# A change to a kernel

A Trainium2 kernel in raw Bass. Each change is traced through the code before it is run; then its result is given, and at the end why.

## The inputs

From the reference program:

~~~python
kernel_name = 'mk_metaformer_d2_conv_nchw512_r4_7f288f'
~~~

The reference program's inputs, by name, type and shape:

~~~text
x: float32 [8, 128, 16, 16]
L0_conv_w_qkv: float32 [384, 128, 1, 1]
L0_conv_w_dw: float32 [384, 1, 5, 5]
L0_conv_w_pw: float32 [384, 8, 1, 1]
L0_conv_w_proj: float32 [128, 256, 1, 1]
L0_conv_bn_gamma: float32 [128]
L0_conv_bn_beta: float32 [128]
L0_conv_bn_mean: float32 [128]
L0_conv_bn_var: float32 [128]
L0_ffn_gate_w: float32 [8, 128]
L0_ffn_w1: float32 [8, 128, 512]
L0_ffn_b1: float32 [8, 512]
L0_ffn_w2: float32 [8, 512, 128]
L0_ffn_b2: float32 [8, 128]
L1_conv_wq: float32 [128, 128]
L1_conv_bq: float32 [128]
L1_conv_wk: float32 [128, 128]
L1_conv_bk: float32 [128]
L1_conv_wv: float32 [128, 128]
L1_conv_bv: float32 [128]
L1_conv_wo: float32 [128, 128]
L1_conv_bo: float32 [128]
L1_ffn_router_w: float32 [16, 128]
L1_ffn_gate_w: float32 [16, 128, 256]
L1_ffn_up_w: float32 [16, 128, 256]
L1_ffn_down_w: float32 [16, 256, 128]
~~~

## The kernel

This version passes the check below. Parts that the changes do not touch are left out, as marked.

~~~python
from contextlib import ExitStack
import concourse.bass as bass
from concourse import mybir
F32 = mybir.dt.float32
F16 = mybir.dt.float16
I32 = mybir.dt.int32
ALU = mybir.AluOpType
ACT = mybir.ActivationFunctionType
AX = mybir.AxisListType
C = 128
B, HW = 8, 16
S = HW * HW
T = B * S
CH = 512
NCH = T // CH
TT = T // 128
HD = 16
KS = 5
EDGE = KS // 2
G8 = 8
NG = 3 * C // G8
GT = C // G8
NH = C // HD
GU = 4
UPT = GT // GU
ORDER = (1, 2, 0)
UNITS = [(t, v) for t in ORDER for v in range(UPT)]
CWR = 3
STEPS = {3 * n + 1: (0, n) for n in range(B + 3)} | {4 * 2 * UPT + 6 + n: (1, n) for n in range(B + 1)}
MAPS_AHEAD = 4
# ... lines 31 to 33 left out
LN_C_EPS, LN_T_EPS, BN_EPS, DIV_EPS = 1e-6, 1e-5, 1e-5, 1e-15
W1_LOADS = 4
RING = 8
def block_count(experts):
    return (2 * T - experts) // 128 + experts
NB0, NB1 = block_count(E0), block_count(E1)
ATT_SCALE = float(C) ** -0.5
V_BANKS = (6, 7, 2, 3)
P_BANKS = (3, 6)
MASKED = -1e30
def metaformer(nc, x, w_qkv, w_dw, w_pw, w_proj, bn_gamma, bn_beta, bn_mean, bn_var,
# ... lines 45 to 48 left out
    tok_dram = [nc.dram_tensor(f"tok{r}", (T, C), F32, kind="Internal").ap() for r in range(2)]
    y_dram = [nc.dram_tensor(f"y{r}", (2 * T + NB * 128, C), F32, kind="Internal").ap()
              for r, NB in enumerate((NB0, NB1))]
    ctx = ExitStack()
    with ctx:
        def sb(name, shape, dt=F32, own=ctx):
            return own.enter_context(nc.sbuf_tensor(name, shape, dt))
        def sem(name):
            return ctx.enter_context(nc.semaphore(name))
        bank = [ctx.enter_context(nc.psum_tensor(f"bank{i}", [128, CH], F32)) for i in range(8)]
# ... lines 59 to 62 left out
        before = sb("before", [128, 128], F16)
# ... lines 64 to 70 left out
        act_scratch = sb("act_scratch", [128, 1])
        (W_Q, W_K, W_V, W_P0, W_P1, W_AQ, W_AK, W_AV, W_AO, W_SM) = range(10)
        wT = sb("wT", [128, 10, 128])
        SM = {n: i for i, n in enumerate(
            ["gamma", "beta", "mean", "var", "bq", "bk", "bv", "bo"])}
        ROUT0, ROUT1 = 8, 8 + E0
        B1ROW = ROUT1 + E1
        SMROWS = B1ROW + E0 * M0
        bn = sb("bn", [128, 4])
        def vec(name):
            return wT[:, W_SM, SM[name]:SM[name] + 1]
        xs = sb("xs", [128, T])
        xc = sb("xc", [128, T])
        xn = sb("xn", [128, T])
        ln_sq = sb("ln_sq", [128, T])
        ln_r = sb("ln_r", [128, 2, TT])
        ln_diag = sb("ln_diag", [128, 2, 4, 128])
        att = [xc, ln_sq]
        rt = [sb(f"rt{i}", [128, TT, E1]) for i in range(5)]
        chosen = sb("chosen", [128, TT, E1], F16)
# ... lines 91 to 93 left out
        SCAN = 8
# ... lines 95 to 106 left out
        cmap = sb("cmap", [128, 3, GT, HW * B], F32, conv_ctx)
        cw = sb("cw", [128, CWR, GU, KS, 128], F32, conv_ctx)
        conv_out = sb("conv_out", [128, 2, GU, HW * B], F32, conv_ctx)
        dw_band = sb("dw_band", [128, KS, NG, HW], F32, conv_ctx)
        pw_in = sb("pw_in", [128, G8, NG], F32, conv_ctx)
# ... lines 112 to 162 left out
        ln_cent, ln_sqd = sem("ln_cent"), sem("ln_sqd")
# ... lines 164 to 168 left out
        dw_rows_in = sem("dw_rows_in")
        map_in = [sem(f"map_in{u}") for u in range(len(UNITS))]
        band_mm, band_out = sem("band_mm"), sem("band_out")
        cw_built = [sem("cw_built_pool"), sem("cw_built_dve")]
        conv_mm, conv_copied = sem("conv_mm"), sem("conv_copied")
        conv_sent = [sem(f"conv_sent{i}") for i in range(2)]
        kv_turned, kv_copied, kv_mm, kv_masked = sem("kv_turned"), sem("kv_copied"), sem("kv_mm"), sem("kv_masked")
        nd_mm, den_step, att_div = sem("nd_mm"), sem("den_step"), sem("att_div")
        att_turned, att_out = sem("att_turned"), sem("att_out")
        proj_mm, x1_ready = sem("proj_mm"), sem("x1_ready")
        rt_mm, rt_chain, rt_diff, rt_exp = sem("rt_mm"), sem("rt_chain"), sem("rt_diff"), sem("rt_exp")
        rt_mask, rt_prefix, rt_place, rt_value = sem("rt_mask"), sem("rt_prefix"), sem("rt_place"), sem("rt_value")
        rt_blocks, rt_weights, rt_ended, rt_expert = (sem("rt_blocks"), sem("rt_weights"), sem("rt_ended"),
                                                      sem("rt_expert"))
        rt_inverse, rt_table = sem("rt_inverse"), sem("rt_table")
        rows_mm, rows_copied = sem("rows_mm"), sem("rows_copied")
        rows_out = [sem("rows_out0"), sem("rows_out1")]
        moe_w = [sem("moe_w0"), sem("moe_w1")]
        y_in = [sem(f"y_in{c}") for c in range(NCH)]
        y_weighed, y_added, y_turned, x_moe = sem("y_weighed"), sem("y_added"), sem("y_turned"), sem("x_moe")
        class Moe:
            def __init__(m, n):
                m.gathered = [sem(f"m{n}_gathered{i}") for i in range(RING)]
                m.scattered = [sem(f"m{n}_scattered{i}") for i in range(RING)]
                m.turned = sem(f"m{n}_turned")
                m.x_copied = sem(f"m{n}_x_copied")
                m.w = sem(f"m{n}_w")
                m.up = sem(f"m{n}_up")
                m.h_in = sem(f"m{n}_h_in")
                m.act = sem(f"m{n}_act")
                m.down = sem(f"m{n}_down")
                m.y = sem(f"m{n}_y")
        moe = [Moe(0), Moe(1)]
        sq_qk_mm, sq_qk_out, sq_v_mm, sq_v_out = sem("sq_qk_mm"), sem("sq_qk_out"), sem("sq_v_mm"), sem("sq_v_out")
        sq_s, sq_max, sq_nmax, sq_exp, sq_inv, sq_norm = (sem("sq_s"), sem("sq_max"), sem("sq_nmax"),
                                                          sem("sq_exp"), sem("sq_inv"), sem("sq_norm"))
        sq_turned, sq_copied, sq_mm, sq_out = sem("sq_turned"), sem("sq_copied"), sem("sq_mm"), sem("sq_out")
        wo_mm, x3_ready = sem("wo_mm"), sem("x3_ready")
        stored = sem("stored")
        block = ctx.enter_context(nc.Block())
        def nd_bank(i):
            return 6 + i % 2 if i < B else (6, 7, 0, 1)[(i - B) % 4]
        def conv_send(queue, u, i):
            t, v = UNITS[u]
            g = v * GU + i
            queue.dma_start(heads_agg[t][G8 * g:G8 * (g + 1), :, :, :].rearrange("p x y b -> p x (y b)"),
                            conv_out[:, u % 2, i, :]).then_inc(conv_sent[u % 2], 16)
        def build_weights(engine, u, i):
            t, v = UNITS[u]
            gt = v * GU + i
            g = (gt // 2) * 6 + 2 * t + gt % 2
            if u >= CWR:
                engine.wait_ge(conv_mm, u - CWR + 1)
            engine.tensor_tensor(
                cw[:, u % CWR, i, :, :].rearrange("p k (o x) -> p k o x", x=HW),
                pw_in[:, :, g].unsqueeze(1).unsqueeze(3).broadcast_to([128, KS, G8, HW]),
                dw_band[:, :, g, :].unsqueeze(2).broadcast_to([128, KS, G8, HW]),
                ALU.mult).then_inc(cw_built[i % 2], 1)
        def chunk(t, c, n=CH):
            return t[:, c * n:(c + 1) * n]
        @block.sync
        def _(sp):
            for c in range(NCH):
                sp.dma_start(xs[:, c * CH:(c + 1) * CH].rearrange("p (b s) -> p b s", b=2),
                             x_v[:, 2 * c:2 * c + 2, :]).then_inc(x_in[c], 16)
            def rows_store(r):
                for c in range(NCH):
                    sp.wait_ge(rows_copied, NCH * r + c + 1)
                    sp.dma_start(tok_dram[r][c * CH:(c + 1) * CH, :].rearrange("(t p) c -> p t c", p=128),
                                 chunk(ln_sq, c).rearrange("p (t c) -> p t c", c=C)).then_inc(rows_out[r], 16)
            def y_load(r, NB):
                for i in range(RING):
                    sp.wait_ge(moe[r].scattered[i], 16 * ((NB - i + RING - 1) // RING))
                for c in range(NCH):
                    for k, dst in enumerate((xc, ln_sq)):
                        sp.dma_start(chunk(dst, c).rearrange("p (t c) -> p t c", c=C),
                                     y_dram[r][k * T + c * CH:k * T + (c + 1) * CH, :]
                                     .rearrange("(t p) c -> p t c", p=128)).then_inc(y_in[c], 16)
            sp.dma_start(dw_raw[:, :, :, :], w_dw.rearrange("(g i) a h w -> g (i a) h w", i=G8)).then_inc(qkv_in, 16)
            sp.dma_start(pw_raw[:, :, :], w_pw.rearrange("(g o) i h w -> g o (i h w)", o=G8)).then_inc(qkv_in, 16)
            sp.dma_start(wraw[:, W_P0:W_P1 + 1, :], w_proj.rearrange("o (a i) h w -> o a (i h w)", a=2))\
                .then_inc(w_in, 16)
            for i, v in enumerate((bn_gamma, bn_beta, bn_mean, bn_var, bq, bk, bv, bo)):
                sp.dma_start(wraw[i:i + 1, W_SM, :], v.rearrange("(a n) -> a n", a=1)).then_inc(w_in, 16)
            sp.dma_start(wraw[ROUT0:ROUT0 + E0, W_SM, :], gate_w).then_inc(w_in, 16)
            sp.dma_start(wraw[ROUT1:ROUT1 + E1, W_SM, :], router_w).then_inc(w_in, 16)
            sp.dma_start(wraw[B1ROW:SMROWS, W_SM, :], b1.rearrange("e (k p) -> (e k) p", p=128)).then_inc(w_in, 16)
            for i, w in ((W_AQ, wq), (W_AK, wk), (W_AV, wv), (W_AO, wo)):
                sp.dma_start(wraw[:, i, :], w).then_inc(w_in, 16)
            for n in range(len(UNITS) + MAPS_AHEAD):
                if n < len(UNITS):
                    t, v = UNITS[n]
                    sp.wait_ge(head_a, NCH * (n // UPT + 1))
                    for g in range(v * GU, (v + 1) * GU):
                        sp.dma_start(cmap[:, t, g, :],
                                     heads_raw[t][G8 * g:G8 * (g + 1), :, :, :].rearrange("p x y b -> p x (y b)"))\
                            .then_inc(map_in[n], 16)
                if n >= MAPS_AHEAD:
                    sp.wait_ge(conv_copied, n - MAPS_AHEAD + 1)
                    for i in (1, 3):
                        conv_send(sp, n - MAPS_AHEAD, i)
            sp.wait_ge(conv_mm, len(UNITS))
            sp.dma_start(w_up0[:, :].rearrange("p (e f) -> p e f", e=E0), w1.rearrange("e c f -> c e f"))\
                .then_inc(moe_w[0], 16)
            sp.dma_start(w_down0[:, :].rearrange("p (e h) -> p e h", h=C), w2.rearrange("e (k p) h -> p (e k) h", p=128))\
                .then_inc(moe_w[0], 16)
            sp.wait_ge(x1_ready, NCH)
            sp.dma_start(b2_all[:, :], b2.rearrange("(a e) f -> a (e f)", a=1).broadcast_to([128, E0 * C]))\
                .then_inc(moe_w[0], 16)
            rows_store(0)
            w_up1_v = w_up1[:, :].rearrange("p (e g f) -> p e g f", e=E1, g=2)
            w_down1_v = w_down1[:, :].rearrange("p (e k h) -> p e k h", e=E1, k=2)
            for i in range(W1_LOADS):
                es = slice(i * E1 // W1_LOADS, (i + 1) * E1 // W1_LOADS)
                sp.wait_ge(moe[0].turned, 4 * i + 4)
                sp.dma_start(w_up1_v[:, es, 0, :], gate_ws[es].rearrange("e c f -> c e f")).then_inc(moe_w[1], 16)
                sp.dma_start(w_up1_v[:, es, 1, :], up_ws[es].rearrange("e c f -> c e f")).then_inc(moe_w[1], 16)
                sp.dma_start(w_down1_v[:, es, :, :], down_ws[es].rearrange("e (k p) h -> p e k h", p=128))\
                    .then_inc(moe_w[1], 16)
            y_load(0, NB0)
            rows_store(1)
            y_load(1, NB1)
            for c in range(NCH):
                sp.wait_ge(x_moe, NCH + c + 1)
                sp.dma_start(out_v[:, 2 * c:2 * c + 2, :],
                             xs[:, c * CH:(c + 1) * CH].rearrange("p (b s) -> p b s", b=2)).then_inc(stored, 16)
            sp.wait_ge(stored, 16 * NCH)
        NLOADS = 1 + 8 + 3 + 4
        @block.gpsimd
        def _(pool):
            pool.memset(ident[:, :], 0.0).then_inc(norm_consts, 1)
            pool.memset(center[:, :], -1.0 / C).then_inc(norm_consts, 1)
            pool.memset(mean_w[:, :], 1.0 / C).then_inc(norm_consts, 1)
            pool.memset(ones[:, :], 1.0).then_inc(norm_consts, 1)
            for i, v in enumerate((LN_C_EPS, LN_T_EPS, BN_EPS)):
                pool.memset(eps[:, i:i + 1], v).then_inc(norm_consts, 1)
            pool.wait_ge(norm_consts, 7)
            pool.affine_select(out=ident[:, :], in_=ident[:, :], compare_op=ALU.not_equal, fill=1.0,
# ... lines 307 to 341 left out
            def table(out, pattern, base, step):
                pool.iota(out, pattern, base=base, channel_multiplier=step,
                          allow_small_or_imprecise_dtypes=True).then_inc(tables, 1)
            table(iota[:, :], [[1, 128]], 0, 0)
            table(pair_id[:, 0, :], [[128, TT]], 1, 1)
# ... lines 347 to 353 left out
            pool.wait_ge(band_out, 9)
            for u in range(len(UNITS)):
                for i in (0, 2):
                    build_weights(pool, u, i)
            def pair_values(r, NB):
                pool.wait_ge(rt_blocks, r + 1)
                pool.tensor_tensor(block_val[:, :, 0:NB], block_hot[:, :, 0:NB],
                                   pair_id[:, :, :].rearrange("p k t -> p (k t)").unsqueeze(2)
                                   .broadcast_to([128, 2 * TT, NB]), ALU.mult).then_inc(rt_value, 1)
            def moe_pool(r, NB):
                m = moe[r]
                LAG = RING - 1
# ... lines 366 to 387 left out
        def _(act):
            def tile_rows(w):
                return w.rearrange("(h t d) k -> t h d k", t=3, d=HD)
            qkv_rows = tile_rows(w_qkv.rearrange("o i h w -> o (i h w)"))
            for t in ORDER:
                act.dma_start(wraw[:, W_Q + t, :], qkv_rows[t]).then_inc(qkv_in, 16)
            def load_table(func):
                act.activation(act_scratch[:, :], eps[:, 0:1], func)
            def ln_roots(n, e, between=None):
                load_table(ACT.Sqrt)
                for c in range(NCH):
                    act.wait_ge(ln_cent, NCH * n + c + 1)
                    act.activation(chunk(ln_sq, c), bank[c][:, :], ACT.Square).then_inc(ln_sqd, 1)
                if between:
                    between()
                for c in range(NCH):
                    act.wait_ge(ln_var, NCH * n + c + 1)
                    act.activation(ln_r[:, 0, 4 * c:4 * c + 4], bank[4 + c][:, 0:4], ACT.Sqrt,
                                   bias=eps[:, e:e + 1]).then_inc(ln_root, 1)
            act.wait_ge(norm_consts, 9)
            def turn_dw():
                act.wait_ge(qkv_in, 16 * 5)
                act.activation(dw_row[:, :, :, :].rearrange("g k i c -> g i k c"), dw_raw[:, :, :, :], ACT.Copy)\
                    .then_inc(dw_rows_in, 1)
            ln_roots(0, 0, turn_dw)
            def heads(n, t):
                for c in range(NCH):
                    act.wait_ge(qkv_mm, NCH * n + c + 1)
                    src = bank[c][:, :].rearrange("p (b y x) -> p b y x", b=2, y=HW)
                    def to(m):
                        return m[:, :, :, 2 * c:2 * c + 2].rearrange("p x y b -> p b y x")
                    if t == 0:
                        act.activation(to(q_relu), src, ACT.Relu).then_inc(q_relued, 1)
                    act.activation(to(heads_raw[t]), src, ACT.Copy).then_inc(head_a, 1)
            heads(0, ORDER[0])
            for k in range(9):
                act.wait_ge(band_mm, k + 1)
                if k < 8:
                    act.activation(dw_band[:, :, :, 2 * k:2 * k + 2].rearrange("p k g x -> p x (k g)"),
                                   bank[4 + k % 4][:, 0:2 * KS * NG].rearrange("p (x n) -> p x n", x=2),
                                   ACT.Copy).then_inc(band_out, 1)
                else:
                    act.activation(pw_in[:, :, :].rearrange("p o g -> p (o g)"), bank[4][:, 0:G8 * NG],
                                   ACT.Copy).then_inc(band_out, 1)
            for n in (1, 2):
                heads(n, ORDER[n])
            act.wait_ge(w_ready, 6)
            act.activation(bn[:, 0:1], vec("var"), ACT.Sqrt, bias=eps[:, 2:3]).then_inc(bn_step, 1)
            def kv_copy(h, b):
                i = h * B + b
                act.wait_ge(kv_turned, i + 1)
                if i >= 2:
                    act.wait_ge(kv_mm, i - 1)
                if i == 0:
                    act.wait_ge(kv_ones, 1)
                src = bank[2 + i % 2][:, :].rearrange("p (j q) -> p j q", j=4)
                act.activation(kvT[:, i % 2, 0:2, 0:128], src[:, 0:2, :], ACT.Relu)
                act.activation(kvT[:, i % 2, 2:4, 0:128], src[:, 2:4, :], ACT.Copy).then_inc(kv_copied, 1)
            def att_copy(h, b):
                i = h * B + b
                act.wait_ge(att_turned, i + 1)
                act.activation(att[h][:, b * S:(b + 1) * S].rearrange("p (y x) -> p x y", x=HW),
                               bank[4 + (i + 1) % 2][:, S:2 * S].rearrange("p (x y) -> p x y", x=HW),
                               ACT.Copy).then_inc(att_out, 1)
            for s in range(GU * len(UNITS)):
                if s in STEPS:
                    h, n = STEPS[s]
                    if n < B:
                        kv_copy(h, n)
                    if h == 0 and n >= 3:
                        att_copy(0, n - 3)
                if s % GU == GU - 1:
                    u = s // GU
                    act.wait_ge(conv_mm, u + 1)
                    if u >= 2:
                        act.wait_ge(conv_sent[u % 2], 16 * GU * (u // 2))
                    act.activation(conv_out[:, u % 2, :, :], bank[u % 2][:, :].rearrange("p (g n) -> p g n", g=GU),
                                   ACT.Relu if UNITS[u][0] == 0 else ACT.Copy).then_inc(conv_copied, 1)
                    act.wait_ge(conv_copied, u + 1)
                    for i in (0, 2):
                        conv_send(act, u, i)
            for b in range(B):
                att_copy(1, b)
            def router_exp(r):
                act.wait_ge(rt_diff, r + 1)
                act.activation(rv[:, 3, :], rv[:, 2, :], ACT.Exp).then_inc(rt_exp, 1)
            def token_rows(r):
                for c in range(NCH):
                    act.wait_ge(rows_mm, NCH * r + c + 1)
                    act.activation(chunk(ln_sq, c), bank[4 + c][:, :], ACT.Copy).then_inc(rows_copied, 1)
            def moe_act(r, NB):
                m = moe[r]
                load_table((ACT.Gelu_apprx_tanh, ACT.Silu)[r])
                for n in range(NB + 1):
# ... lines 482 to 486 left out
                    if n >= 1:
                        j = n - 1
                        if r == 0:
# ... lines 490 to 492 left out
                            act.activation(h_cols[:, j % 2, :], h_in[:, j % 2, :], ACT.Gelu_apprx_tanh)\
                                .then_inc(m.act, 1)
                        else:
                            act.wait_ge(m.up, j + 1)
                            if j >= 2:
# ... lines 498 to 500 left out
            def weigh_first(r):
                act.wait_ge(rt_weights, r + 1)
                for i in range(TT):
                    if i % 4 == 0:
                        act.wait_ge(y_in[i // 4], 32 * (r + 1))
                    act.activation(xc[:, i * 128:(i + 1) * 128], xc[:, i * 128:(i + 1) * 128], ACT.Copy,
                                   scale=pair_w[:, 0, i:i + 1]).then_inc(y_weighed, 1)
# ... lines 508 to 514 left out
            for c in range(NCH):
                for j, (dst, b) in enumerate(((sq_q, "bq"), (sq_k, "bk"))):
                    act.wait_ge(sq_qk_mm, 2 * c + j + 1)
                    act.activation(chunk(dst, c), bank[4 * j + c % 2][:, :], ACT.Identity,
                                   bias=vec(b)).then_inc(sq_qk_out, 1)
            for i in range(B + 2):
# ... lines 521 to 545 left out
        def _(dve):
            def ln_scale(n, between=None):
                for c in range(NCH):
                    dve.wait_ge(ln_sqd, NCH * n + c + 1)
                    dve.tensor_copy(chunk(xc, c), bank[c][:, :]).then_inc(ln_kept, 1)
                for c in range(NCH + 1):
                    if c == 2 and between:
# ... lines 553 to 565 left out
                    if c >= 1:
                        g = NCH * n + c - 1
                        dve.wait_ge(ln_spread, g + 1)
                        dve.tensor_tensor(chunk(xn, c - 1), chunk(xc, c - 1), bank[3 + c][:, :], ALU.mult)\
                            .then_inc(ln_out, 1)
            dve.wait_ge(norm_consts, 9)
            def conv_weights():
                dve.wait_ge(w_turned, 1)
                dve.tensor_copy(wT[:, W_Q:W_V + 1, :], bank[0][:, 0:3 * 128].rearrange("p (j q) -> p j q", q=128))\
                    .then_inc(w_ready, 1)
                dve.wait_ge(dw_zero, 1)
                dve.tensor_copy(dw_t[0:G8 * KS, :, :].rearrange("p k g -> p (k g)"), bank[1][0:G8 * KS, 0:KS * NG])\
                    .then_inc(w_ready, 1)
                dve.tensor_copy(pw_t[:, :, :].rearrange("p o g -> p (o g)"), bank[2][0:G8, 0:G8 * NG])\
                    .then_inc(w_ready, 1)
            ln_scale(0, conv_weights)
            dve.wait_ge(w_turned, 2)
            dve.tensor_copy(wT[:, W_P0:W_P0 + 4, :], bank[6][:, :].rearrange("p (j q) -> p j q", q=128))\
                .then_inc(w_ready, 1)
            dve.tensor_copy(wT[:, W_AV:W_AO + 1, :], bank[7][:, 0:2 * 128].rearrange("p (j q) -> p j q", q=128))\
                .then_inc(w_ready, 1)
            dve.tensor_copy(wT[:, W_SM, 0:SMROWS], bank[7][:, 256:256 + SMROWS]).then_inc(w_ready, 1)
            def mask(h, b):
                i = h * B + b
                dve.wait_ge(kv_mm, i + 1)
                if h == 1:
                    dve.wait_ge(nd_mm, b + 1)
                kv = bank[4 + i % 2]
                dve.tensor_tensor(kvm[:, b, 0:128], kv[:, 0:128], blk16[:, :], ALU.mult)
                dve.tensor_scalar(kvm[:, b, 128:128 + NH], blk16[:, 0:128:HD], kv[:, 128:129], None,
                                  ALU.mult).then_inc(kv_masked, 1)
            def divide(h, b):
                i = h * B + b
                nd = bank[nd_bank(i)][:, 0:2 * (128 + NH)].rearrange("p (j n) -> p j n", j=2)
                d0, d1 = den[:, i % 2, 0, :, :], den[:, i % 2, 1, :, :]
                dve.wait_ge(nd_mm, i + 1)
                dve.tensor_scalar(d0, nd[:, :, 128:128 + NH], DIV_EPS, None, ALU.add).then_inc(den_step, 1)
                dve.wait_ge(den_step, 2 * i + 1)
                dve.reciprocal(d1, d0).then_inc(den_step, 1)
                dve.wait_ge(den_step, 2 * i + 2)
                if i >= 2:
                    dve.wait_ge(att_turned, i - 1)
                dve.tensor_tensor(att_rows[:, i % 2, :, :].rearrange("p j (h d) -> p j h d", d=HD),
                                  nd[:, :, 0:128].rearrange("p j (h d) -> p j h d", d=HD),
                                  d1.unsqueeze(3).broadcast_to([128, 2, NH, HD]), ALU.mult)\
                    .then_inc(att_div, 1)
            dve.wait_ge(band_out, 9)
            for u in range(CWR - 1):
                for i in (1, 3):
                    build_weights(dve, u, i)
            dve.wait_ge(att_consts, 3)
            for s in range(GU * len(UNITS)):
                if s % 2 == 1 and s // GU + CWR - 1 < len(UNITS):
                    build_weights(dve, s // GU + CWR - 1, s % GU)
                if s in STEPS:
                    h, n = STEPS[s]
                    if 0 <= n - 1 < B:
                        mask(h, n - 1)
                    if h == 0 and 0 <= n - 2 < B:
                        divide(0, n - 2)
            dve.wait_ge(bn_step, 1)
            dve.reciprocal(bn[:, 1:2], bn[:, 0:1]).then_inc(bn_step, 1)
            dve.wait_ge(bn_step, 2)
            dve.tensor_tensor(bn[:, 2:3], vec("gamma"), bn[:, 1:2], ALU.mult).then_inc(bn_step, 1)
            dve.wait_ge(bn_step, 3)
            dve.tensor_tensor(bn[:, 3:4], vec("mean"), bn[:, 2:3], ALU.mult).then_inc(bn_step, 1)
            dve.wait_ge(bn_step, 4)
            dve.tensor_tensor(bn[:, 3:4], vec("beta"), bn[:, 3:4], ALU.subtract).then_inc(bn_step, 1)
            dve.wait_ge(bn_step, 5)
            dve.tensor_scalar(xs[:, :], xs[:, :], bn[:, 3:4], None, ALU.add).then_inc(bn_step, 1)
            for n in range(B + 4):
                if n >= 5 and n % 2 == 1:
                    c = (n - 5) // 2
                    dve.wait_ge(proj_mm, c + 1)
                    if c == 0:
                        dve.wait_ge(bn_step, 6)
                    dve.scalar_tensor_tensor(out=chunk(xs, c), in0=bank[2 + c % 2][:, :], scalar=bn[:, 2:3],
                                             in1=chunk(xs, c), op0=ALU.mult, op1=ALU.add).then_inc(x1_ready, 1)
                if n < B:
                    divide(1, n)
            n_rt = [0]
            def step(ins):
                n_rt[0] += 1
                ins.then_inc(rt_chain, 1)
                dve.wait_ge(rt_chain, n_rt[0])
            def router(r, E, NB):
                l2, eq, oh1, oh2, sc = (t[:, :, 0:E] for t in rt)
                lg = bank[0][:, 0:TT * E].rearrange("p (t e) -> p t e", e=E)
                m1, m2, d, ex = (rv[:, i, :] for i in range(4))
                mx, sm = rv[:, 4, :], rv[:, 5, :]
                def per_e(v):
                    return v.unsqueeze(2).broadcast_to([128, TT, E])
                rk = rank[:, 0:E].unsqueeze(1).broadcast_to([128, TT, E])
                dve.wait_ge(rt_mm, NCH * (r + 1))
                if r == 0:
                    dve.wait_ge(tables, 12 + E1)
                for src, top, oh in ((lg, m1, oh1), (l2, m2, oh2)):
                    step(dve.tensor_reduce(top, src, AX.X, ALU.max))
                    step(dve.tensor_tensor(eq, src, per_e(top), ALU.is_equal))
                    step(dve.tensor_tensor(sc, eq, rk, ALU.mult))
                    step(dve.tensor_reduce(mx, sc, AX.X, ALU.max))
                    step(dve.tensor_tensor(oh, sc, per_e(mx), ALU.is_equal))
                    if oh is oh1:
                        step(dve.scalar_tensor_tensor(out=l2, in0=oh1, scalar=MASKED, in1=lg,
                                                      op0=ALU.mult, op1=ALU.add))
                dve.tensor_tensor(chosen[:, :, 0:E], oh1, oh2, ALU.add).then_inc(rt_mask, 1)
                dve.tensor_tensor(d, m2, m1, ALU.subtract).then_inc(rt_diff, 1)
                dve.wait_ge(rt_prefix, r + 1)
                prefix = bank[1][:, 0:TT * E].rearrange("p (t e) -> p t e", e=E)
                total = bank[1][:, TT * E:2 * TT * E].rearrange("p (t e) -> p t e", e=E)
                a, b = (t[:, :, 0:E] for t in tsum)
                step(dve.tensor_copy(a[:, SCAN:, :], total))
# ... lines 678 to 705 left out
                def pairs(t, n):
                    return t.rearrange("p k t -> p (k t)").unsqueeze(2).broadcast_to([128, 2 * TT, n])
                def along(n):
                    return iota[:, 0:n].unsqueeze(1).broadcast_to([128, 2 * TT, n])
                dve.tensor_tensor(block_hot[:, :, 0:NB], along(NB), pairs(place[:, 1, :, :], NB), ALU.is_equal)\
                    .then_inc(rt_blocks, 1)
# ... lines 712 to 736 left out
            def moe_vector(r, E, NB, w_up):
                m = moe[r]
                UP = (F0, 2 * F1)[r]
                dve.wait_ge(moe_w[r], 16 * (3, 3 * W1_LOADS)[r])
                e = {}
                for n in range(NB + 3):
# ... lines 743 to 748 left out
                    if 0 <= n - 1 < NB:
                        j = n - 1
                        if r == 0:
# ... lines 752 to 754 left out
                            dve.tensor_tensor(h_in[:, j % 2, :].rearrange("p (k s) -> p k s", k=M0),
                                              bank[2 + j % 2][:, :].rearrange("p (k s) -> p k s", k=M0),
                                              wT[:, W_SM, bass.ds(e[j] * M0 + B1ROW, M0)].unsqueeze(2)
                                              .broadcast_to([128, M0, 128]), ALU.add).then_inc(m.h_in, 1)
                        else:
                            dve.wait_ge(m.act, j + 1)
                            if j >= 2:
# ... lines 762 to 764 left out
                    if n >= 3:
# ... lines 766 to 770 left out
                        if r == 0:
                            ins = dve.tensor_tensor(y_rows[:, j % RING, :], bank[6 + j % 2][:, 0:C],
                                                    b2_all[:, bass.ds(ej * C, C)], ALU.add)
                        else:
                            ins = dve.tensor_copy(y_rows[:, j % RING, :], bank[6 + j % 2][:, 0:C])
                        ins.then_inc(m.y, 1)
            def moe_sum(r):
                dve.wait_ge(rt_weights, r + 1)
                for c in range(NCH + 1):
                    for i in range(4 * c, min(4 * c + 4, TT)):
                        rows = slice(i * 128, (i + 1) * 128)
                        dve.wait_ge(y_weighed, TT * r + i + 1)
                        dve.scalar_tensor_tensor(out=xc[:, rows], in0=ln_sq[:, rows], scalar=pair_w[:, 1, i:i + 1],
                                                 in1=xc[:, rows], op0=ALU.mult, op1=ALU.add).then_inc(y_added, 1)
                    if c >= 1:
                        dve.wait_ge(y_turned, NCH * r + c)
                        dve.tensor_tensor(chunk(xs, c - 1), chunk(xs, c - 1), bank[c - 1][:, :], ALU.add)\
                            .then_inc(x_moe, 1)
            ln_scale(1)
# ... lines 790 to 797 left out
            for i in range(B + 6):
# ... lines 799 to 818 left out
                if i >= 7 and i % 2 == 1:
                    c = (i - 7) // 2
                    dve.wait_ge(wo_mm, c + 1)
                    dve.scalar_tensor_tensor(out=chunk(xs, c), in0=bank[7][:, :], scalar=vec("bo"),
                                             in1=chunk(xs, c), op0=ALU.add, op1=ALU.add).then_inc(x3_ready, 1)
            ln_scale(3)
            router(1, E1, NB1)
# ... lines 826 to 828 left out
        def _(pe):
            pe.wait_ge(norm_consts, 9)
            def keep_clock(b, n):
                for _ in range(n):
                    pe.matmul(bank[b][:, :], ident[:, :], ones[:, :].unsqueeze(1).broadcast_to([128, 4, 128]),
                              start=True, stop=True)
            def layer_norm(n, ready, before=None, between=None, after=None):
                for c in range(NCH + 1):
                    if before and c < NCH:
                        before(c)
                    if c >= 1:
                        pe.wait_ge(*ready(c - 1))
                        pe.matmul(bank[c - 1][:, :], center[:, :], chunk(xs, c - 1), start=True, stop=True)\
                            .then_inc(ln_cent, 1)
                LAG = 2
                for s in range(NCH + LAG + 1):
                    if s < NCH:
                        pe.wait_ge(ln_sqd, NCH * n + s + 1)
                        for i in range(4):
                            mm = pe.matmul(bank[4 + s][:, i:i + 1], ln_sq[:, (4 * s + i) * 128:(4 * s + i + 1) * 128],
                                           mean_w[:, :], start=True, stop=True)
                        mm.then_inc(ln_var, 1)
                    if s == 2 and between:
# ... lines 852 to 855 left out
                    if 0 <= c < NCH:
                        pe.wait_ge(ln_inv, 2 * (NCH * n + c) + 2)
                        pe.matmul(bank[4 + c][:, :], ones[:, :],
                                  ln_diag[:, c % 2, :, :].rearrange("p j q -> p (j q)"),
                                  start=True, stop=True).then_inc(ln_spread, 1)
                    if after and 0 <= c - 1:
                        pe.wait_ge(ln_out, NCH * n + c)
                        after(c - 1)
            def turn_weights():
                pe.wait_ge(qkv_in, 16 * 5)
                pe.wait_ge(ln_kept, 3)
                pe.wait_ge(dw_rows_in, 1)
                for i in range(3):
                    pe.transpose(bank[0][:, i * 128:(i + 1) * 128], wraw[:, W_Q + i, :], ident[:, :])
                for k in range(KS):
                    pe.transpose(bank[1][0:G8 * KS, k * NG:(k + 1) * NG],
                                 dw_row[:, k, :, :].rearrange("g i c -> g (i c)"), ident[0:NG, 0:NG])
                for o in range(G8):
                    mm = pe.transpose(bank[2][0:G8, o * NG:(o + 1) * NG], pw_raw[:, o, :], ident[0:NG, 0:NG])
                mm.then_inc(w_turned, 1)
            def head(n, c):
                if n == 0:
                    pe.wait_ge(w_ready, 3)
                else:
                    pe.wait_ge(head_a, NCH * (n - 1) + c + 1)
                pe.matmul(bank[c][:, :], wT[:, W_Q + ORDER[n], :], chunk(xn, c), start=True, stop=True)\
                    .then_inc(qkv_mm, 1)
            layer_norm(0, lambda c: (x_in[c], 16), between=turn_weights, after=lambda c: head(0, c))
            pe.wait_ge(consts, 6)
            for k in range(8):
                if k >= 4:
                    pe.wait_ge(band_out, k - 3)
                for j in range(2):
                    x = 2 * k + j
                    mm = pe.matmul(bank[4 + k % 4][:, j * KS * NG:(j + 1) * KS * NG],
                                   band[:, x, :, :].rearrange("p i x -> p (i x)"),
                                   dw_t[:, :, :].rearrange("p k g -> p (k g)"), start=True, stop=True)
                mm.then_inc(band_mm, 1)
            pe.wait_ge(band_out, 5)
            pe.matmul(bank[4][:, 0:G8 * NG], spread[:, :, :].rearrange("p i x -> p (i x)"),
                      pw_t[:, :, :].rearrange("p o g -> p (o g)"), start=True, stop=True).then_inc(band_mm, 1)
            for n in (1, 2):
                for c in range(NCH):
                    head(n, c)
            pe.wait_ge(w_in, 16 * NLOADS)
            pe.wait_ge(band_out, 9)
            for i in range(6):
                pe.transpose(bank[6 + i // 4][:, (i % 4) * 128:(i % 4 + 1) * 128], wraw[:, W_P0 + i, :], ident[:, :])
            pe.transpose(bank[7][:, 256:256 + SMROWS], wraw[0:SMROWS, W_SM, :], ident[0:SMROWS, 0:SMROWS])\
                .then_inc(w_turned, 1)
            def turn_kv(h, b):
                i = h * B + b
                if i >= 2:
                    pe.wait_ge(kv_copied, i - 1)
                for j in range(4):
                    kv = (heads_raw, heads_agg)[h][1 + j // 2]
                    mm = pe.transpose(bank[2 + i % 2][:, j * 128:(j + 1) * 128],
                                      kv[:, (j % 2) * 8:(j % 2) * 8 + 8, :, b], ident[:, :])
                mm.then_inc(kv_turned, 1)
            def kv_product(h, b):
                i = h * B + b
                pe.wait_ge(kv_copied, i + 1)
                if i >= 2:
                    pe.wait_ge(kv_masked, i - 1)
                if i >= 3:
                    pe.wait_ge(att_out, min(i - 2, B))
                for j in range(2):
                    mm = pe.matmul(bank[4 + i % 2][:, 0:129], kvT[:, i % 2, j, 0:128],
                                   kvT[:, i % 2, 2 + j, 0:129], start=(j == 0), stop=(j == 1))
                mm.then_inc(kv_mm, 1)
            def num_den(h, b):
                i = h * B + b
                pe.wait_ge(kv_masked, i + 1)
                if i in (B + 2, B + 3):
                    pe.wait_ge(conv_copied, len(UNITS))
                elif i >= 2:
                    pe.wait_ge(att_div, i - 1 if i < B + 2 else i - 3)
                n = 128 + NH
                for j in range(2):
                    mm = pe.matmul(bank[nd_bank(i)][:, j * n:(j + 1) * n],
                                   (q_relu, heads_agg[0])[h][:, 8 * j:8 * j + 8, :, b], kvm[:, b, :],
                                   start=True, stop=True)
                mm.then_inc(nd_mm, 1)
            def turn_rows(h, b):
                i = h * B + b
                pe.wait_ge(att_div, i + 1)
                pe.wait_ge(kv_masked, min(i + 2, (h + 1) * B))
                if i >= 2:
                    pe.wait_ge(att_out, i - 1)
                for j in range(2):
                    mm = pe.transpose(bank[4 + (i + 1) % 2][:, S + j * 128:S + (j + 1) * 128],
                                      att_rows[:, i % 2, j, :], ident[:, :])
                mm.then_inc(att_turned, 1)
            stages = (turn_kv, kv_product, num_den, turn_rows)
            pe.wait_ge(head_a, 3 * NCH)
            pe.wait_ge(q_relued, NCH)
            pe.wait_ge(w_ready, 6)
            for s in range(GU * len(UNITS)):
                if s in STEPS:
                    h, n = STEPS[s]
                    if (h, n) == (1, 0):
                        for i in range(2):
                            pe.wait_ge(conv_sent[i], 16 * GU * UPT)
                    for lag, stage in enumerate(stages[0:4 if h == 0 else 2]):
                        if 0 <= n - lag < B:
                            stage(h, n - lag)
                u, i = s // GU, s % GU
                t, v = UNITS[u]
                if i == 0:
                    pe.wait_ge(map_in[u], 16 * GU)
                    if u >= 2:
                        pe.wait_ge(conv_copied, u - 1)
                pe.wait_ge(cw_built[i % 2], 2 * u + i // 2 + 1)
                for k in (2, 1, 3, 0, 4):
                    y0, y1 = max(0, EDGE - k), min(HW, HW + EDGE - k)
                    mm = pe.matmul(bank[u % 2][:, i * 128 + y0 * B:i * 128 + y1 * B], cw[:, u % CWR, i, k, :],
                                   cmap[:, t, v * GU + i, (y0 + k - EDGE) * B:(y1 + k - EDGE) * B],
                                   start=(k == EDGE), stop=(k == 4))
                if i == GU - 1:
                    mm.then_inc(conv_mm, 1)
            for i in range(2):
                pe.wait_ge(conv_sent[i], 16 * GU * len(UNITS) // 2)
            for n in range(B + 3):
                if n < B:
                    num_den(1, n)
                if 2 <= n < B + 2:
                    turn_rows(1, n - 2)
                if n >= 4 and n % 2 == 0:
                    c = (n - 4) // 2
                    pe.wait_ge(att_out, B + 2 * c + 2)
                    if c >= 2:
                        pe.wait_ge(x1_ready, c - 1)
                    for h in range(2):
                        mm = pe.matmul(bank[2 + c % 2][:, :], wT[:, W_P0 + h, :], chunk(att[h], c),
                                       start=(h == 0), stop=(h == 1))
                    mm.then_inc(proj_mm, 1)
            def logits(E, row):
                def product(c):
                    for i in range(4 * c, 4 * c + 4):
                        mm = pe.matmul(bank[0][:, i * E:(i + 1) * E], xn[:, i * 128:(i + 1) * 128],
                                       wT[:, W_SM, row:row + E], start=True, stop=True)
                    mm.then_inc(rt_mm, 1)
                return product
            def token_rows():
                for c in range(NCH):
                    for i in range(4):
                        mm = pe.transpose(bank[4 + c][:, i * 128:(i + 1) * 128],
                                          xn[:, (4 * c + i) * 128:(4 * c + i + 1) * 128], ident[:, :])
                    mm.then_inc(rows_mm, 1)
            def slots(r, E, NB):
                n = TT * E
                pe.wait_ge(rt_mask, r + 1)
                mask = chosen[:, :, 0:E]
                pe.matmul(bank[1][:, 0:n].rearrange("p (t e) -> p t e", e=E), before[:, :], mask,
                          start=True, stop=True)
                pe.matmul(bank[1][:, n:2 * n].rearrange("p (t e) -> p t e", e=E), ones16[:, :], mask,
                          start=True, stop=True).then_inc(rt_prefix, 1)
                pe.wait_ge(rt_ended, r + 1)
                pe.transpose(bank[0][0:1, 0:128], ended[:, 0:1], ident[:, :]).then_inc(rt_expert, 1)
                pe.wait_ge(rt_blocks, r + 1)
                keep_clock(3, 2)
                pe.wait_ge(rt_value, r + 1)
                for i in range(2 * TT):
                    if i % TT == 0:
                        pe.wait_ge(rt_place, 2 * r + i // TT + 1)
                    mm = pe.matmul(bank[2][:, 0:NB], place_hot[:, i, :], block_val[:, i, 0:NB],
                                   start=(i == 0), stop=(i == 2 * TT - 1))
                mm.then_inc(rt_inverse, 1)
                keep_clock(3, 2)
            def moe_tensor(r, E, NB, w_down):
                m = moe[r]
                K = (M0, 2)[r]
                UP = (F0, 2 * F1)[r]
# ... lines 1029 to 1031 left out
                for n in range(NB + 3):
# ... lines 1033 to 1037 left out
                    if 0 <= n - 1 < NB:
# ... lines 1039 to 1043 left out
                        for i in range(UP // 128):
                            mm = pe.matmul(bank[2 + j % 2][:, i * 128:(i + 1) * 128],
                                           w_block[:, j % 3, i * 128:(i + 1) * 128], x_cols[:, j % 2, :],
                                           start=True, stop=True)
                        mm.then_inc(m.up, 1)
                    if n >= 3:
# ... lines 1050 to 1059 left out
            def y_columns(r):
                def turn(c):
                    if c == 0 and r == 0:
                        pe.wait_ge(y_in[0], 32)
                        keep_clock(7, 2)
                    pe.wait_ge(y_added, TT * r + 4 * c + 4)
                    for i in range(4):
                        mm = pe.transpose(bank[c][:, i * 128:(i + 1) * 128],
                                          xc[:, (4 * c + i) * 128:(4 * c + i + 1) * 128], ident[:, :])
                    mm.then_inc(y_turned, 1)
                return turn
            layer_norm(1, lambda c: (x1_ready, c + 1), after=logits(E0, ROUT0))
            token_rows()
            slots(0, E0, NB0)
            moe_tensor(0, E0, NB0, w_down0)
            def queries_keys(c):
                for j in range(2):
                    if c >= 2:
                        pe.wait_ge(sq_qk_out, 2 * (c - 2) + j + 1)
                    pe.matmul(bank[4 * j + c % 2][:, :], wT[:, W_AQ + j, :], chunk(xn, c),
                              start=True, stop=True).then_inc(sq_qk_mm, 1)
            layer_norm(2, lambda c: (x_moe, c + 1), before=y_columns(0), after=queries_keys)
            for g in range(4):
                for j in range(4):
                    i = 4 * g + j
                    mm = pe.matmul(bank[V_BANKS[g]][:, j * 128:(j + 1) * 128], xn[:, i * 128:(i + 1) * 128],
                                   wT[:, W_AV, :], start=True, stop=True)
                mm.then_inc(sq_v_mm, 1)
            def scores(b):
                if b == 0:
                    pe.wait_ge(sq_qk_out, 2 * NCH)
                if b == 2:
                    pe.wait_ge(sq_v_out, 4)
                if b >= 3:
                    pe.wait_ge(sq_exp, 2 * (b - 2))
                for j in range(2):
                    mm = pe.matmul(bank[b % 3][:, j * S:(j + 1) * S],
                                   sq_q[:, b * S + j * 128:b * S + (j + 1) * 128],
                                   sq_k[:, b * S:(b + 1) * S], start=True, stop=True)
                mm.then_inc(sq_s, 1)
            def turn_p(b):
                pe.wait_ge(sq_norm, 2 * (b + 1))
                if b >= 2:
                    pe.wait_ge(sq_copied, b - 1)
                for j in range(2):
                    for m in range(2):
                        mm = pe.transpose(bank[P_BANKS[b % 2]][:, m * S + j * 128:m * S + (j + 1) * 128],
                                          sq_pn[:, b % 2, j, m * 128:(m + 1) * 128], ident[:, :])
                mm.then_inc(sq_turned, 1)
            def weigh_v(b):
                pe.wait_ge(sq_copied, b + 1)
                if b == 0:
                    pe.wait_ge(sq_v_out, 4)
                if b >= 2:
                    pe.wait_ge(sq_out, b - 1)
                for m in range(2):
                    mm = pe.matmul(bank[4 + b % 2][:, 0:S], sq_vT[:, 2 * b + m, :], sq_pT[:, b % 2, m, :],
                                   start=(m == 0), stop=(m == 1))
                mm.then_inc(sq_mm, 1)
            for i in range(B + 5):
# ... lines 1120 to 1125 left out
                if i >= 6 and i % 2 == 0:
                    c = (i - 6) // 2
                    pe.wait_ge(sq_out, 2 * c + 2)
                    if c >= 1:
                        pe.wait_ge(x3_ready, c)
                    pe.matmul(bank[7][:, :], wT[:, W_AO, :],
                              sq_o[:, 2 * c:2 * c + 2, :].rearrange("p b s -> p (b s)"), start=True, stop=True)\
                        .then_inc(wo_mm, 1)
            layer_norm(3, lambda c: (x3_ready, c + 1), after=logits(E1, ROUT1))
# ... lines 1135 to 1139 left out
_INS = ['x', 'L0_conv_w_qkv', 'L0_conv_w_dw', 'L0_conv_w_pw', 'L0_conv_w_proj', 'L0_conv_bn_gamma',
# ... lines 1141 to 1144 left out
def kernel(**inputs):
# ... lines 1146 to 1151 left out
    for name in _INS:
        a = _np.ascontiguousarray(inputs[name])
        arrays[f"in_{name}_dram"] = a
        args.append(nc.dram_tensor(f"in_{name}_dram", a.shape, _mybir.dt.from_np(a.dtype), kind="ExternalInput").ap())
    args.append(nc.dram_tensor("out_dram", (B, C, HW, HW), F32, kind="ExternalOutput").ap())
    metaformer(nc, *args)
    r = _run(nc, [arrays], core_ids=[0])
    return r.results[0]["out_dram"]
~~~

## The check

Each version is built for the chip and then run in the instruction-level simulator with its race detector on. The run must end, and the outputs must be finite and agree with the reference within bounds. A version can fail by a data race, a semaphore race, a deadlock, NaN or inf, wrong values, a read of memory that it has not written, or a refusal by the build. The simulator fills memory that was never written with NaN and refuses most reads of bytes that still belong to an earlier tile.

## Change 1, to the kernel above

~~~diff
--- before.py
+++ after.py
@@ -207,7 +207,9 @@
         stored = sem("stored")
         block = ctx.enter_context(nc.Block())
         def nd_bank(i):
-            return 6 + i % 2 if i < B else (6, 7, 0, 1)[(i - B) % 4]
+            return 6 + i % 2 if i < B else (6, 7, 1)[(i - B) % 3]
+        def proj_bank(c):
+            return (2, 3, 0, 2)[c]
         def conv_send(queue, u, i):
             t, v = UNITS[u]
             g = v * GU + i
@@ -268,6 +270,8 @@
                     for i in (1, 3):
                         conv_send(sp, n - MAPS_AHEAD, i)
             sp.wait_ge(conv_mm, len(UNITS))
+            for i in range(2):
+                sp.wait_ge(conv_sent[i], 16 * GU * len(UNITS) // 2)
             sp.dma_start(w_up0[:, :].rearrange("p (e f) -> p e f", e=E0), w1.rearrange("e c f -> c e f"))\
                 .then_inc(moe_w[0], 16)
             sp.dma_start(w_down0[:, :].rearrange("p (e h) -> p e h", h=C), w2.rearrange("e (k p) h -> p (e k) h", p=128))\
@@ -639,7 +643,7 @@
                     dve.wait_ge(proj_mm, c + 1)
                     if c == 0:
                         dve.wait_ge(bn_step, 6)
-                    dve.scalar_tensor_tensor(out=chunk(xs, c), in0=bank[2 + c % 2][:, :], scalar=bn[:, 2:3],
+                    dve.scalar_tensor_tensor(out=chunk(xs, c), in0=bank[proj_bank(c)][:, :], scalar=bn[:, 2:3],
                                              in1=chunk(xs, c), op0=ALU.mult, op1=ALU.add).then_inc(x1_ready, 1)
                 if n < B:
                     divide(1, n)
@@ -926,10 +930,10 @@
             def num_den(h, b):
                 i = h * B + b
                 pe.wait_ge(kv_masked, i + 1)
-                if i in (B + 2, B + 3):
+                if i == B + 2:
                     pe.wait_ge(conv_copied, len(UNITS))
                 elif i >= 2:
-                    pe.wait_ge(att_div, i - 1 if i < B + 2 else i - 3)
+                    pe.wait_ge(att_div, i - 1 if i < B + 2 else i - 2)
                 n = 128 + NH
                 for j in range(2):
                     mm = pe.matmul(bank[nd_bank(i)][:, j * n:(j + 1) * n],
@@ -973,6 +977,11 @@
                                    start=(k == EDGE), stop=(k == 4))
                 if i == GU - 1:
                     mm.then_inc(conv_mm, 1)
+            pe.wait_ge(att_out, B)
+            pe.wait_ge(kv_copied, 2 * B)
+            pe.wait_ge(conv_copied, len(UNITS) - 1)
+            for c in range(3):
+                pe.matmul(bank[proj_bank(c)][:, :], wT[:, W_P0, :], chunk(att[0], c), start=True, stop=False)
             for i in range(2):
                 pe.wait_ge(conv_sent[i], 16 * GU * len(UNITS) // 2)
             for n in range(B + 3):
@@ -983,12 +992,11 @@
                 if n >= 4 and n % 2 == 0:
                     c = (n - 4) // 2
                     pe.wait_ge(att_out, B + 2 * c + 2)
-                    if c >= 2:
-                        pe.wait_ge(x1_ready, c - 1)
-                    for h in range(2):
-                        mm = pe.matmul(bank[2 + c % 2][:, :], wT[:, W_P0 + h, :], chunk(att[h], c),
-                                       start=(h == 0), stop=(h == 1))
-                    mm.then_inc(proj_mm, 1)
+                    if c == 3:
+                        pe.wait_ge(x1_ready, 1)
+                        pe.matmul(bank[proj_bank(c)][:, :], wT[:, W_P0, :], chunk(att[0], c), start=True, stop=False)
+                    pe.matmul(bank[proj_bank(c)][:, :], wT[:, W_P1, :], chunk(att[1], c), start=False, stop=True)\
+                        .then_inc(proj_mm, 1)
             def logits(E, row):
                 def product(c):
                     for i in range(4 * c, 4 * c + 4):
~~~

### Trace

1. The diff, hunk by hunk.
- Hunk 1: `nd_bank` for i ≥ B cycles over (6, 7, 1) instead of (6, 7, 0, 1); new `proj_bank(c)` = (2, 3, 0, 2).
- Hunk 2: SP waits `conv_sent[0]`, `conv_sent[1]` ≥ 16·4·12//2 = 384 before the `w_up0` load.
- Hunk 3: the DVE projection epilogue reads `bank[proj_bank(c)]`.
- Hunk 4: `num_den` waits: `conv_copied` only at i = 10; `att_div` ≥ i − 2 from i = 11.
- Hunk 5: after the conv loop, PE waits `att_out` ≥ 8, `kv_copied` ≥ 16, `conv_copied` ≥ 11, then opens groups in banks 2, 3, 0 from `att[0]`.
- Hunk 6: the later loop closes each group with `att[1]`; c = 3 opens its own after `x1_ready` ≥ 1; the wait `x1_ready, c - 1` is removed.

2. Constants. GT = 16, UPT = 4, len(UNITS) = 12, s runs 0..47, NCH = 4. STEPS for h = 0: s = 1, 4, …, 31 (n = 0..10). For h = 1: s = 38 + n, so 38..46 (n = 0..8). Unit u writes `bank[u % 2]`: unit 10 bank 0, unit 11 bank 1.

3. The new `nd_bank` ring. i = 8..15 gives banks 6, 7, 1, 6, 7, 1, 6, 7. Does each write wait for the previous reader of its bank? The last read in `divide` is the `tensor_tensor` carrying `att_div`, which reaches i + 1 after divide i.
- i = 8, bank 6: previous user i = 6, needs 7; waits i − 1 = 7.
- i = 9, bank 7: previous user i = 7, needs 8; waits 8.
- i = 10, bank 1: previous reader is the ACT copy of unit 11; waits `conv_copied` ≥ 12.
- i = 11, bank 6: previous user i = 8, needs 9; waits i − 2 = 9.
- i = 13, bank 1: previous i = 10, needs 11; waits 11.
- i = 15, bank 7: previous i = 12, needs 13; waits 13.
The earlier `d0` read is ordered before that increment through `den_step`. `divide` calls the same `nd_bank`, so writer and reader agree.

4. Early matmuls, the input. `att[0]` is `xc`, written by `att_copy(0, n - 3)` for n = 3..10, b = 0..7, each incrementing `att_out`. The wait for 8 covers all of them; h = 1 copies come only after the conv loop and depend on later PE work, so 8 is met only by the h = 0 copies. `wT[:, W_P0, :]` is covered by `pe.wait_ge(w_ready, 6)`. Operands are fp32 SBUF, output 512 fp32 columns, one bank: legal.

5. Early matmuls, the banks.
- Banks 2 and 3 were last written by `turn_kv` i = 14, 15 and read by `kv_copy`. `kv_copied` ≥ 16 follows the Copy of i = 15. The Relu read before it carries no increment. The Trainium skill, PSUM page, calls the ScalarE queue strict FIFO, and the existing `turn_kv` wait relies on the same increment for the same pair; the new wait adds no new kind of dependence, though completion of the Relu is inferred from the later instruction.
- Bank 0 was last read by the copy of unit 10, which takes `conv_copied` to 11. The wait is 11. Unit 11's copy may still run, on bank 1, a different bank.
Both close on the hunk 5 waits.

6. Do the open groups survive? The Trainium skill, PSUM page, states that a `first_mm` matmul clears the written-bits of its own bank only, and that a later matmul without it adds where bits are set. Between opening and closing, PE writes: `num_den` to banks 6, 7, 1; `turn_rows` to banks 4, 5. None touches 2, 3 or 0 except c = 3. Order: c = 0 closes at n = 4, c = 1 at n = 6, c = 2 at n = 8, c = 3 opens in bank 2 at n = 10, after c = 0 closed. No ACT or DVE write lands in those banks. Each chunk sums W_P0·att[0] then W_P1·att[1], as before.

7. The removed wait. It guarded reuse of banks 2 and 3. Now c = 2 has bank 0 alone; c = 3 reuses bank 2 after `x1_ready` ≥ 1, the increment on the DVE read of chunk 0 from `proj_bank(0)` = 2. DVE reads c after `proj_mm` ≥ c + 1, attached to the closing matmul; matmuls complete in program order per the TensorE page of the Trainium skill. Did the old `x1_ready` ≥ 2 at c = 3 cover anything later? `layer_norm(1)` writes `bank[c - 1]` after `x1_ready` ≥ c.
- Bank 0 after `x1_ready` ≥ 1. New: bank 0 now holds projection chunk 2, read by DVE in the instruction that takes `x1_ready` to 3. This is a suspicion.

8. Following it. PE order: n = 8 closes c = 2 in bank 0 (`proj_mm` = 3); n = 9 `turn_rows(1, 7)`; n = 10 waits `att_out` ≥ 16, `x1_ready` ≥ 1, c = 3 matmuls; then `pe.matmul(bank[0][:, :], center, chunk(xs, 0), start=True)` after `x1_ready` ≥ 1. Is DVE's read of c = 2 ordered before it? DVE loop: c = 0 at n = 5, c = 1 at n = 7 (before `divide(1, 7)`), c = 2 at n = 9, c = 3 at n = 11. The last DVE signal PE waits on is `att_div` ≥ 16 in `turn_rows(1, 7)`, from `divide(1, 7)` at n = 7. `att_out` ≥ 16 comes from ACT after `att_turned` ≥ 16, again resting only on divide 7. The c = 2 read is issued after divide 7, at n = 9, so nothing PE waits on follows it. `layer_norm(1)` has no `before`, and its first loop is fully printed: c = 0 does nothing, c = 1 waits `ready(0)` = (`x1_ready`, 1) and writes bank 0. The PE write of bank 0 and the DVE read of bank 0 are unordered. In the passing code bank 0 held `num_den` i = 14, released by `att_div`.

9. Other `layer_norm(1)` banks. Bank 1 after `x1_ready` ≥ 2: last reader divide i = 13, covered. Bank 2 after ≥ 3: holds chunk 3, read at the fourth increment. In the passing code bank 2 held c = 2 (needs 3, closed) and bank 3 held c = 3 (needs 4, closed). Now chunk 3 sits in bank 2, and PE overwrites it after only `x1_ready` ≥ 3, while DVE reads it next. A second unordered write against read, on bank 2. Bank 3 after ≥ 4 is safe.

10. Deadlock. ACT reaches `kv_copied` 16 at s = 45, `att_out` 8 at s = 31, `conv_copied` 11 at s = 43, all from PE work already issued. `x1_ready` ≥ 1 needs `proj_mm` ≥ 1, from n = 4. No cycle forms.

11. Hunk 2. Each `conv_sent[i]` gets 6 units × 4 DMAs × 16 = 384, the final total; SP's own sends precede the wait. It is met and is unambiguous. What `w_up0` aliases is among the lines left out.

12. Weighing. Steps 3 to 6, 10 and 11 close. Two missing orderings remain, both structural: the centring matmul into bank 0 against the DVE read of chunk 2, then the one into bank 2 against the read of chunk 3. In time the bank 0 read probably finishes first, but no semaphore orders it; the bank 2 pair is unordered too and may overlap. The race detector is expected to report a PSUM data race at the start of `layer_norm(1)`, ahead of any wrong values.

Verdict before the run: it fails with a data race (chance of passing: 3 in 100).

### Result

The version failed with a data race.

~~~text
PsumBankConflict: PSUM bank conflict (core 0): PE WRITE(bank0) and the earlier DVE READ(bank0) both use PSUM bank 0, partitions 0-31, and nothing orders them: the earlier instruction is DVE instruction #134 and engine PE is only synchronized with DVE instructions through #133.
Prior Instruction I-2255 : DVE TensorScalarPtr wait:S[proj_mm]>=3 out=[dt.float32@xs_set+1024:[[2048, 128], [1, 512]]] in=[dt.float32@bank0_set:[[512, 128], [1, 512]], dt.float32@bn_set+2:[[4, 128], [1, 1]], dt.float32@xs_set+1024:[[2048, 128], [1, 512]]] op0=AluOpType.mult reverse0=False op1=AluOpType.add reverse1=False apply_transpose=False is_tensor_scalar_addr=False is_scalar_tensor_tensor=True is_tensor_tensor_scan=False negate_second_output=False  update:S[x1_ready]++1
Current Instruction I-5969 :  PE Matmult wait:S[x1_ready]>=1 out=[dt.float32@bank0_set:[[512, 128], [1, 512]]] in=[dt.float32@xs_set:[[2048, 128], [1, 512]], dt.float32@center_set:[[128, 128], [1, 128]]] start_tensor_calc=True stop_tensor_calc=True tile_size=(128, 128) tile_position=(0, 0)  update:S[ln_cent]++1
~~~

## Trying a fix

Steps 8 and 9 found it: PE I-5969 writes `bank0` after `x1_ready` ≥ 1, while DVE I-2255, instruction #134 against #133, reads chunk 2 after `proj_mm` ≥ 3. Bank 2 has the same slip. By the `x1_ready` counts alone, chunk c needs a bank numbered at least c, so `proj_bank` is a place to repair.

~~~diff
--- before.py
+++ after.py
@@ -210,5 +210,5 @@
             return 6 + i % 2 if i < B else (6, 7, 1)[(i - B) % 3]
         def proj_bank(c):
-            return (2, 3, 0, 2)[c]
+            return (0, 3, 2, 3)[c]
         def conv_send(queue, u, i):
             t, v = UNITS[u]
@@ -994,5 +994,5 @@
                     pe.wait_ge(att_out, B + 2 * c + 2)
                     if c == 3:
-                        pe.wait_ge(x1_ready, 1)
+                        pe.wait_ge(x1_ready, 2)
                         pe.matmul(bank[proj_bank(c)][:, :], wT[:, W_P0, :], chunk(att[0], c), start=True, stop=False)
                     pe.matmul(bank[proj_bank(c)][:, :], wT[:, W_P1, :], chunk(att[1], c), start=False, stop=True)\
~~~

Banks 0, 2 and 3 now have their last projection reads at `x1_ready` 1, 3 and 4, exactly what `layer_norm(1)` waits for. Chunk 3 reopens bank 3 after `x1_ready` ≥ 2, when chunk 1 has been read; DVE reaches that read from `proj_mm` ≥ 2, so no cycle forms. The early groups keep the same three released banks. The remaining risk is a fault elsewhere in the change, such as aliasing in left-out lines, and looks small. Chance of passing: 92 in 100.

The patched version passed the check.

The pass confirms that the new order of banks with `x1_ready` ≥ 2 satisfies the race detector and the value check; the patched version was not run on a chip. The patch cures the fault and keeps the three early groups. Chunk 3 now opens after the second increment instead of the first, as the original kernel's wait did. Raising the counts passed to `layer_norm(1)` was another place to mend. No run tested the other hunks alone.

## Why change 1 failed

The rule comes from the kernel's code: `layer_norm(1)` overwrites bank k after `x1_ready` ≥ k + 1, and of the projection reads that count covers only those of chunks 0 to k. In the original kernel chunks 2 and 3 sat in banks 2 and 3, and bank 0 last held `num_den` i = 14, covered by `att_div` ≥ 16.

A chip is exposed too: by the PSUM page of the Trainium skill, two engines on one bank and quadrant at once raise `PSUM_COLLISION`, and a colliding reader mostly gets wrong data. Whether the two overlap in time is not run.

The trace in hindsight. Step 8 decided the case and holds; step 7 had raised the suspicion. Step 9's bank 2 race follows from the code but was not shown by a run, since the check stopped earlier. Step 12's timing remarks were guesses. Step 5 inferred that the Relu read is complete from the later Copy's increment; the patched version keeps that `kv_copied` wait, and its pass settles the point for the simulator only. Step 11 left the aliasing of `w_up0` to left-out lines.

To carry over. When a change reassigns PSUM banks, check the next phase's first write to each bank as well as reuse inside the changed loop: that write must be ordered, by its own wait or by an earlier one, after the instruction that now reads that bank last.
